# A change to a kernel

A Trainium2 kernel in Tile for eight cores. Each change is traced through the code before it is run; then its result is given, and at the end why.

## The inputs

From the reference program:

~~~python
kernel_name = 'mk_prb_d1_jaxref_r8_8cc22e'
~~~

The reference program's inputs, by name, type and shape, before any split over the cores:

~~~text
L0_attn_x: bfloat16 [32, 256, 128]
L0_attn_Wq: bfloat16 [128, 128]
L0_attn_Wk: bfloat16 [128, 128]
L0_attn_Wv: bfloat16 [128, 256]
L0_attn_Wg: bfloat16 [128, 256]
L0_attn_Wgk: bfloat16 [128, 4]
L0_attn_bgk: bfloat16 [4]
L0_attn_Wo: bfloat16 [256, 128]
L0_attn_gnorm_w: bfloat16 [64]
L0_ffn_gate_w: bfloat16 [128, 8]
L0_ffn_w1: bfloat16 [8, 128, 512]
L0_ffn_b1: bfloat16 [8, 512]
L0_ffn_w2: bfloat16 [8, 512, 128]
L0_ffn_b2: bfloat16 [8, 128]
~~~

## The kernel

This version passes the check below.

~~~python
import ml_dtypes
import numpy as np
from concourse import mybir, bass
from concourse.libnrt import (TRN2_NUM_CORES_PER_NODE, PhysicalAddress,
                              get_dma_mask_from_physical, logical_to_physical_core_id)
from concourse.kernels.custom_comms.operand import DstId, remote_transfer
BF = mybir.dt.bfloat16
F16 = mybir.dt.float16
F32 = mybir.dt.float32
I32 = mybir.dt.int32
U16 = mybir.dt.uint16
ACTF = mybir.ActivationFunctionType
ALU = mybir.AluOpType
AX = mybir.AxisListType
ENG = mybir.EngineType
NB = 4
NJ = 8
CAP = 192
NSLOT = 8 * CAP
BIG = 1e30
def input_shard_spec():
    return {"L0_attn_x": (("core_a", "core_b", "hbm"), None, None)}
def _routes(node):
    table = {}
    for lg in range(TRN2_NUM_CORES_PER_NODE):
        ps = logical_to_physical_core_id(lg, node, trn_type="TRN2")
        p0 = logical_to_physical_core_id(lg - lg % 8, node, trn_type="TRN2")
        table[ps] = (lg % 8, p0, get_dma_mask_from_physical(ps, p0))
    return table
def _bf_consts():
    i = np.arange(128)
    u, t = i[:, None], i[None, :]
    parts = {
        "ident": np.eye(128),
        "cm": np.eye(128) - 1.0 / 128.0,
        "lt": (u < t) * 1.0,
        "gt": (u > t) * 1.0,
        "le": (u <= t) * 1.0,
        "bigi": -BIG * np.eye(128),
        "blk": ((u // 64) == (t // 64)) / 64.0,
        "sel16": ((u % 16) == (t % 16)) * 1.0,
        "ec": (i[:, None] == 0) * CAP * np.tile(np.arange(8), 8)[None, :],
    }
    off, cols = {}, []
    n = 0
    for k, v in parts.items():
        off[k] = (n, v.shape[1])
        n += v.shape[1]
        cols.append(v)
    return np.concatenate(cols, 1).astype(ml_dtypes.bfloat16), off
def _f_consts():
    p = np.arange(128)[:, None]
    jj = np.arange(8)[None, :]
    e = np.arange(8)
    parts = {
        "tok": 256.0 * (jj // 2) + 2 * p + (jj % 2),
        "tie": np.tile(8.0 - e, 8)[None, :].repeat(128, 0),
        "q16": np.arange(16)[None, :].repeat(128, 0),
        "c96": np.arange(96)[None, :].repeat(128, 0),
        "g8": (p // 16 == np.arange(8)[None, :]) * 1.0,
    }
    off, cols = {}, []
    n = 0
    for k, v in parts.items():
        off[k] = (n, v.shape[1])
        n += v.shape[1]
        cols.append(v.astype(np.float32))
    return np.ascontiguousarray(np.concatenate(cols, 1).astype(np.float32)), off
def kernel(tc, ins, outs):
    nc = tc.nc
    out = outs[0]
    x = ins["L0_attn_x"]
    bf_np, bf_off = _bf_consts()
    f_np, f_off = _f_consts()
    bf_tab = nc.inline_tensor(bf_np, name="bf_tab")
    NA = 384
    f_tab = nc.inline_tensor(f_np, name="f_tab")
    V, S, P, T = nc.vector, nc.scalar, nc.gpsimd, nc.tensor
    mm = nc.tensor.matmul
    with tc.sbuf_pool(name="sb", bufs=1) as sb, tc.sbuf_pool(name="wk", bufs=2) as wk, \
            tc.psum_pool(name="ps", bufs=2) as pp, \
            tc.manual_schedule(engines={ENG.PE, ENG.Activation, ENG.DVE, ENG.Pool}):
        def ps(shape, dt, name, tag):
            return pp.tile(shape, dt, name=name, tag=tag, bufs={"d": 2, "a": 4, "o": 1, "r": 1}[tag])
        def sbt(shape, dt, name):
            return sb.tile(shape, dt, name=name)
        def bc(ap, n):
            return ap.unsqueeze(2).to_broadcast([128, ap.shape[1], n])
        xt = sbt([128, NB, 2, 128], BF, "xt")
        cb = sbt([128, bf_np.shape[1]], BF, "cb")
        cf = sbt([128, f_np.shape[1]], F32, "cf")
        def C(k):
            o, n = bf_off[k]
            return cb[:, o:o + n]
        def CF(k):
            o, n = f_off[k]
            return cf[:, o:o + n]
        def ldx(eng, b):
            eng.dma_start(out=xt[:, b], in_=x[b].rearrange("(p j) d -> p j d", j=2))
        gw = sbt([128, 8], BF, "gw")
        wq = sbt([128, 128], BF, "wq")
        wk_ = sbt([128, 128], BF, "wk_")
        wv = sbt([128, 256], BF, "wv")
        wg = sbt([128, 256], BF, "wg")
        wgk = sbt([128, 4], BF, "wgk")
        wo = sbt([128, 2, 128], BF, "wo")
        bgk = sbt([128, 4], F32, "bgk")
        gn = sbt([128, 1], F32, "gn")
        b1p = sbt([128, 512], BF, "b1p")
        b2p = sbt([128, 128], BF, "b2p")
        b1c = sbt([128, 8, 2], BF, "b1c")
        b1f = sbt([128, 8, 2], F32, "b1f")
        w1 = sbt([128, 8, 512], BF, "w1")
        w2 = sbt([128, 8, 4, 128], BF, "w2")
        ones = sbt([128, 128], BF, "ones")
        epsc = sbt([128, 1], F32, "epsc")
        aq = sbt([128, NJ, 128], F16, "aq")
        sel16 = sbt([128, 128], F16, "sel16")
        P.memset(epsc[:], 1e-5)
        P.memset(b1p[:], 0.0)
        P.memset(b2p[:], 0.0)
        P.memset(ones[:], 1.0)
        dum = sbt([128, 512], BF, "dum")
        V.memset(dum[:], 0.0)
        V.memset(aq[:], 0.0)
        def warm(n, tag="d"):
            if n:
                w_ps = ps([128, 512], F32, "warm", tag)
                for _ in range(n):
                    mm(w_ps[:], lhsT=dum[:, 0:128], rhs=dum[:], start=True, stop=True)
        warm(6)
        xv = x.rearrange("b (p j) d -> p b (j d)", j=2)
        xtv = xt[:].rearrange("p b j d -> p b (j d)")
        nc.sync.dma_start(out=xtv[:, 0:2], in_=xv[:, 0:2])
        S.dma_start(out=xtv[:, 2:4], in_=xv[:, 2:4])
        nc.sync.dma_start(out=cb[:, 0:NA], in_=bf_tab[:, 0:NA])
        S.dma_start(out=gw[:], in_=ins["L0_ffn_gate_w"][:, :])
        S.preload_act_table_set("natural_log_exp_and_others")
        P.dma_start(out=bgk[:], in_=ins["L0_attn_bgk"][:].partition_broadcast(128))
        nc.sync.dma_start(out=wgk[:], in_=ins["L0_attn_Wgk"][:, :])
        nc.sync.dma_start(out=cf[:], in_=f_tab[:, :])
        nc.sync.dma_start(out=wq[:], in_=ins["L0_attn_Wq"][:, :])
        nc.sync.dma_start(out=wk_[:], in_=ins["L0_attn_Wk"][:, :])
        nc.sync.dma_start(out=cb[:, NA:], in_=bf_tab[:, NA:])
        nc.sync.dma_start(out=wv[:], in_=ins["L0_attn_Wv"][:, :])
        nc.sync.dma_start(out=wg[:], in_=ins["L0_attn_Wg"][:, :])
        P.dma_start(out=b1c[:], in_=ins["L0_ffn_b1"].rearrange("e (f c) -> f e c", c=4)[:, :, 2:4])
        for hh in range(2):
            P.dma_start(out=gn[64 * hh:64 * hh + 64, :], in_=ins["L0_attn_gnorm_w"].rearrange("(p o) -> p o", o=1))
        nc.sync.dma_start(out=wo[:], in_=ins["L0_attn_Wo"].rearrange("(c p) d -> p c d", p=128))
        nc.sync.dma_start(out=b1p[0:8, :], in_=ins["L0_ffn_b1"][:, :])
        nc.sync.dma_start(out=b2p[0:8, :], in_=ins["L0_ffn_b2"][:, :])
        for q in range(2):
            s = slice(4 * q, 4 * q + 4)
            nc.sync.dma_start(out=w1[:, s], in_=ins["L0_ffn_w1"][s].rearrange("e d f -> d e f"))
            nc.sync.dma_start(out=w2[:, s], in_=ins["L0_ffn_w2"][s].rearrange("e (p c) d -> p e c d", c=4))
        recv = sbt([128, 8, NB, 256], BF, "recv")
        osb = sbt([128, NB, 256], BF, "osb")
        st = sbt([128, NJ, 6], F32, "st")
        mv = sbt([128, NJ, 2], F32, "mv")
        rstd = sbt([128, NJ], F32, "rstd")
        lnv = sbt([128, NJ], F32, "lnv")
        nmr = sbt([128, NJ], F32, "nmr")
        xn = sbt([128, NJ, 128], BF, "xn")
        xnT = sbt([128, NB, 256], BF, "xnT")
        xnf = xnT[:].rearrange("p a b -> p (a b)")
        xT = sbt([128, NJ, 128], BF, "xT")
        xT_ps = ps([128, NJ, 128], BF, "xT_ps", "o")
        xnT_ps = ps([128, NJ, 128], BF, "xnT_ps", "d")
        ghi = sbt([128, 8], BF, "ghi")
        glo = sbt([128, 8], BF, "glo")
        groups = [(0, 3), (3, 6), (6, 8)]
        ytg = [sbt([128, (hi - lo) * CAP + 2], BF, f"yT{lo}") for lo, hi in groups]
        cmg = [sbt([128, 66], U16, f"cm{g}") for g in range(3)]
        for g, (lo, hi) in enumerate(groups):
            P.memset(ytg[g][:, 0:1], 0.0)
            P.memset(ytg[g][:, (hi - lo) * CAP + 1:(hi - lo) * CAP + 2], 0.0)
            P.memset(cmg[g][:, 64:66], 0)
        def stats(q):
            for jj in range(4 * q, 4 * q + 4):
                V.bn_stats(out=st[:, jj, :], in_=xt[:, jj // 2, jj % 2, :])
                T.transpose(out=xT_ps[:, jj, :], in_=xt[:, jj // 2, jj % 2, :], identity=C("ident"))
            for jj in range(4 * q, 4 * q + 4):
                V.bn_aggr(out=mv[:, jj, :], in_=st[:, jj, :])
            js = slice(4 * q, 4 * q + 4)
            S.activation(out=lnv[:, js], in_=mv[:, js, 1], func=ACTF.Ln, bias=epsc[:])
            S.activation(out=rstd[:, js], in_=lnv[:, js], func=ACTF.Exp, scale=-0.5)
            S.copy(out=xT[:, js, :], in_=xT_ps[:, js, :])
        def norm(q):
            js = slice(4 * q, 4 * q + 4)
            V.scalar_tensor_tensor(out=nmr[:, js], in0=mv[:, js, 0], scalar=-1.0, in1=rstd[:, js],
                                   op0=ALU.mult, op1=ALU.mult)
            for i, eng in enumerate((V, P, "a", V)):
                jj = 4 * q + (0, 2, 3, 1)[i]
                xin = xt[:, jj // 2, jj % 2, :]
                if eng == "a":
                    S.activation(out=xn[:, jj, :], in_=xin, func=ACTF.Identity,
                                 scale=rstd[:, jj:jj + 1], bias=nmr[:, jj:jj + 1])
                else:
                    eng.tensor_scalar(out=xn[:, jj, :], in0=xin, scalar1=rstd[:, jj:jj + 1],
                                      scalar2=nmr[:, jj:jj + 1], op0=ALU.mult, op1=ALU.add)
        def xnt(q):
            for jj in range(4 * q, 4 * q + 4):
                T.transpose(out=xnT_ps[:, jj, :], in_=xn[:, jj, :], identity=C("ident"))
            for b in (2 * q, 2 * q + 1):
                S.copy(out=xnT[:, b, :].rearrange("d (p j) -> d j p", j=2), in_=xnT_ps[:, 2 * b:2 * b + 2, :])
        stats(0)
        stats(1)
        cg_ps = ps([128, 8], F32, "cg_ps", "r")
        mm(cg_ps[:], lhsT=C("cm"), rhs=gw[:], start=True, stop=True)
        norm(0)
        V.tensor_copy(out=ghi[:], in_=cg_ps[:])
        V.tensor_tensor(out=glo[:], in0=cg_ps[:], in1=ghi[:], op=ALU.subtract)
        xnt(0)
        warm(2, "a")
        lg_ps = ps([128, NJ, 8], F32, "lg_ps", "r")
        for jj in range(NJ):
            mm(lg_ps[:, jj, :], lhsT=xT[:, jj, :], rhs=ghi[:], start=True, stop=False)
            mm(lg_ps[:, jj, :], lhsT=xT[:, jj, :], rhs=glo[:], start=False, stop=True)
        norm(1)
        mx = sbt([128, NJ], F32, "mx")
        V.tensor_reduce(out=mx[:], in_=lg_ps[:], axis=AX.X, op=ALU.max)
        lm = sbt([128, NJ, 8], F32, "lm")
        V.tensor_tensor(out=lm[:], in0=lg_ps[:], in1=bc(mx[:], 8), op=ALU.subtract)
        warm(1, "a")
        xnt(1)
        warm(2, "a")
        sc = sbt([128, NJ, 8], F32, "sc")
        V.scalar_tensor_tensor(out=sc[:].rearrange("p a b -> p (a b)"), in0=lm[:].rearrange("p a b -> p (a b)"),
                               scalar=0.0, in1=CF("tie"), op0=ALU.is_equal, op1=ALU.mult)
        m2 = sbt([128, NJ], F32, "m2")
        V.tensor_reduce(out=m2[:], in_=sc[:], axis=AX.X, op=ALU.max)
        oh = sbt([128, NJ, 8], BF, "oh")
        V.tensor_tensor(out=oh[:], in0=sc[:], in1=bc(m2[:], 8), op=ALU.is_equal)
        ohf = oh[:].rearrange("p a b -> p (a b)")
        lim = sbt([128, NJ], F32, "lim")
        V.tensor_scalar(out=lim[:], in0=m2[:], scalar1=float(-CAP), scalar2=float(9 * CAP), op0=ALU.mult, op1=ALU.add)
        gk_ps = ps([128, 8, 4], F32, "gk_ps", "d")
        for tt in range(8):
            mm(gk_ps[:, tt, :], lhsT=xnf[:, 128 * tt:128 * tt + 128], rhs=wgk[:], start=True, stop=True)
        rk_ps = ps([128, NJ * 8], F32, "rk_ps", "r")
        mm(rk_ps[:], lhsT=C("lt"), rhs=ohf, start=True, stop=False, skip_group_check=True)
        for k in range(1, NJ):
            mm(rk_ps[:, 8 * k:], lhsT=ones[:], rhs=ohf[:, 0:64 - 8 * k], start=False, stop=False,
               skip_group_check=True)
        mm(rk_ps[:], lhsT=ones[:], rhs=C("ec"), start=False, stop=True, skip_group_check=True)
        z = sbt([128, 8, 4], F32, "z")
        V.tensor_tensor(out=z[:], in0=gk_ps[:], in1=bgk[:].unsqueeze(1).to_broadcast([128, 8, 4]), op=ALU.add)
        za = sbt([128, 32], F32, "za")
        zf = z[:].rearrange("p a b -> p (a b)")
        V.scalar_tensor_tensor(out=za[:], in0=zf, scalar=-1.0, in1=zf, op0=ALU.mult, op1=ALU.min)
        S.activation(out=za[:], in_=za[:], func=ACTF.Exp)
        S.activation(out=za[:], in_=za[:], func=ACTF.Ln, bias=1.0)
        rke = sbt([128, NJ, 8], F32, "rke")
        V.tensor_tensor(out=rke[:], in0=rk_ps[:].rearrange("p (a b) -> p a b", b=8), in1=oh[:], op=ALU.mult)
        pos = sbt([128, NJ], F32, "pos")
        V.tensor_reduce(out=pos[:], in_=rke[:], axis=AX.X, op=ALU.add)
        ovf = sbt([128, NJ], F32, "ovf")
        V.tensor_tensor(out=ovf[:], in0=pos[:], in1=lim[:], op=ALU.is_ge)
        posi = sbt([128, NJ], I32, "posi")
        V.scalar_tensor_tensor(out=posi[:], in0=ovf[:], scalar=4096.0, in1=pos[:], op0=ALU.mult, op1=ALU.add)
        gs = sbt([128, 8, 4], F32, "gs")
        V.scalar_tensor_tensor(out=gs[:].rearrange("p a b -> p (a b)"), in0=zf, scalar=0.0, in1=za[:],
                               op0=ALU.min, op1=ALU.subtract)
        gb = sbt([128, 2, NB, 4], BF, "gb")
        V.tensor_copy(out=gb[:], in_=gs[:].rearrange("p (b t) h -> p t b h", t=2))
        ngb = sbt([128, 2, NB, 4], BF, "ngb")
        V.tensor_scalar(out=ngb[:], in0=gb[:], scalar1=-1.0, scalar2=None, op0=ALU.mult)
        P.tensor_copy(out=sel16[:], in_=C("sel16"))
        qT = sbt([128, 1024], BF, "qT")
        kT = sbt([128, 1024], BF, "kT")
        v = sbt([128, 8, 256], BF, "v")
        wos = sbt([128, 2, 128], BF, "wos")
        def proj_qk(hf, keng):
            cs = slice(512 * hf, 512 * hf + 512)
            q_ps = ps([128, 512], F32, "q_ps", "a")
            mm(q_ps[:], lhsT=wq[:], rhs=xnf[:, cs], start=True, stop=True)
            S.activation(out=qT[:, cs], in_=q_ps[:], func=ACTF.Copy, scale=float(32 ** -0.5))
            k_ps = ps([128, 512], F32, "k_ps", "a")
            mm(k_ps[:], lhsT=wk_[:], rhs=xnf[:, cs], start=True, stop=True)
            keng(out=kT[:, cs], in_=k_ps[:])
        def proj_v(b, veng):
            v_ps = ps([128, 2, 256], F32, "v_ps", "a")
            for i in range(2):
                tt = 2 * b + i
                mm(v_ps[:, i, :], lhsT=xnf[:, 128 * tt:128 * tt + 128], rhs=wv[:], start=True, stop=True)
            veng(out=v[:, 2 * b:2 * b + 2, :], in_=v_ps[:])
        def decay(b):
            d = wk.tile([128, 3, 4, 128], BF, name="d", tag="d", bufs=3)
            gt4 = C("gt").unsqueeze(1).to_broadcast([128, 4, 128])
            for i in range(3):
                d_ps = ps([128, 4, 128], F32, "d_ps", "d")
                mm(d_ps[:], lhsT=C("gt"), rhs=bc(gb[:, i // 2, b], 128), start=True, stop=False,
                   skip_group_check=True)
                if i != 1:
                    mm(d_ps[:], lhsT=C("bigi"), rhs=gt4, start=False, stop=False, skip_group_check=True)
                for h in range(4):
                    gsrc, cst = (gb, "le") if i == 1 else (ngb, "gt")
                    mm(d_ps[:, h], lhsT=gsrc[:, (i + 1) // 2, b, h:h + 1].to_broadcast([128, 128]), rhs=C(cst),
                       start=False, stop=True, skip_group_check=True)
                S.activation(out=d[:, i], in_=d_ps[:], func=ACTF.Exp, scale=1.0 / 16.0)
            return d
        def scores(b, d):
            t0, t1 = 256 * b, 256 * b + 128
            p = wk.tile([128, 4, 384], BF, name="p", tag="p")
            for pr in range(2):
                a_ps = [ps([128, 384], F32, "a_ps", "a") for _ in range(2)]
                for c0, kk in ((0, t0), (256, t1)):
                    for i in range(2):
                        hp = slice(64 * pr + 32 * i, 64 * pr + 32 * i + 32)
                        n = 256 if c0 == 0 else 128
                        mm(a_ps[i][:, c0:c0 + n], lhsT=kT[hp, kk:kk + 128], rhs=qT[hp, kk:kk + n],
                           start=True, stop=True)
                for i in range(2):
                    V.tensor_tensor(out=p[:, 2 * pr + i].rearrange("s (i t) -> s i t", i=3),
                                    in0=a_ps[i][:].rearrange("s (i t) -> s i t", i=3), in1=d[:, :, 2 * pr + i, :],
                                    op=ALU.mult)
            return p
        osv, sqs = {}, {}
        def values(b, p):
            o_ps = ps([128, 2, 256], F32, "o_ps", "o")
            for pr in range(2):
                for h in (2 * pr, 2 * pr + 1):
                    m = 64 * (h % 2)
                    mm(o_ps[m:m + 64, pr, :], lhsT=v[:, 2 * b, 64 * h:64 * h + 64], rhs=p[:, h, 0:256],
                       start=True, stop=False, skip_group_check=True)
                for h in (2 * pr, 2 * pr + 1):
                    m = 64 * (h % 2)
                    mm(o_ps[m:m + 64, pr, 128:256], lhsT=v[:, 2 * b + 1, 64 * h:64 * h + 64],
                       rhs=p[:, h, 256:384], start=False, stop=True, skip_group_check=True)
            osv[b] = sbt([128, 2, 256], BF, f"osv{b}")
            S.copy(out=osv[b][:], in_=o_ps[:])
            sqs[b] = sbt([128, 2, 256], BF, f"sq{b}")
            if b == NB - 1:
                S.activation(out=sqs[b][:], in_=o_ps[:], func=ACTF.Square)
            else:
                P.tensor_tensor(out=sqs[b][:], in0=osv[b][:], in1=osv[b][:], op=ALU.mult)
        def rms(b):
            m_ps = ps([128, 2, 2, 2], F32, "m_ps", "r")
            for t in range(2):
                for c in range(2):
                    mm(m_ps[:, t, c, :], lhsT=sqs[b][:, c, 128 * t:128 * t + 128], rhs=C("blk")[:, 0:128:64],
                       start=True, stop=True)
            rl = wk.tile([128, 8], F32, name="rl", tag="rl")
            rs = wk.tile([128, 2, 2, 2], BF, name="rs", tag="rs")
            S.activation(out=rl[:], in_=m_ps[:].rearrange("p a b c -> p (a b c)"), func=ACTF.Ln, bias=epsc[:])
            S.activation(out=rs[:].rearrange("p a b c -> p (a b c)"), in_=rl[:], func=ACTF.Exp, scale=-0.5)
            return rs
        def rms_apply(b, rs):
            r_ps = ps([128, 2, 256], F32, "r_ps", "r")
            for t in range(2):
                for c in range(2):
                    for i in range(2):
                        mm(r_ps[64 * i:64 * i + 64, c, 128 * t:128 * t + 128],
                           lhsT=rs[:, t, c, i:i + 1].to_broadcast([128, 64]), rhs=C("ident"), start=True, stop=True)
            V.tensor_tensor(out=osv[b][:], in0=osv[b][:], in1=r_ps[:], op=ALU.mult)
        def route_a():
            pq = sbt([128, NJ], I32, "pq")
            V.tensor_scalar(out=pq[:], in0=posi[:], scalar1=15, scalar2=None, op0=ALU.bitwise_and)
            pc = sbt([128, NJ], I32, "pc")
            V.tensor_scalar(out=pc[:], in0=posi[:], scalar1=4, scalar2=None, op0=ALU.logical_shift_right)
            aqs = aq[:, :, 0:16]
            V.tensor_tensor(out=aqs, in0=CF("q16").unsqueeze(1).to_broadcast([128, NJ, 16]), in1=bc(pq[:], 16),
                            op=ALU.is_equal)
            bq = sbt([128, NJ, 96], F16, "bq")
            V.tensor_tensor(out=bq[:], in0=CF("c96").unsqueeze(1).to_broadcast([128, NJ, 96]), in1=bc(pc[:], 96),
                            op=ALU.is_equal)
            V.tensor_tensor(out=aqs, in0=aqs, in1=bc(CF("tok"), 16), op=ALU.mult)
            return aq, bq
        def route_b(bq):
            inv_ps = ps([128, 96], F32, "inv_ps", "r")
            for jj in range(NJ):
                mm(inv_ps[:], lhsT=aq[:, jj, :], rhs=bq[:, jj, :], start=(jj == 0), stop=(jj == NJ - 1))
            inv0 = sbt([128, 96], F16, "inv0")
            V.tensor_copy(out=inv0[:], in_=inv_ps[:])
            return inv0
        xsT = sbt([128, NSLOT], BF, "xsT")
        def route_c(inv0):
            inr_ps = ps([128, 96], F32, "inr_ps", "r")
            mm(inr_ps[:], lhsT=sel16[:], rhs=inv0[:], start=True, stop=True)
            inv = sbt([128, 96], U16, "inv")
            V.tensor_copy(out=inv[:], in_=inr_ps[:])
            for q in range(2):
                P.indirect_copy(xsT[:, 768 * q:768 * q + 768], xnf, inv[:, 48 * q:48 * q + 48], True)
        ssum = sbt([128, NJ], F32, "ssum")
        ew = sbt([128, NJ], F32, "ew")
        b2T = sbt([128, 8], F32, "b2T")
        def weights():
            V.tensor_tensor(out=lm[:], in0=lm[:], in1=bc(rstd[:], 8), op=ALU.mult)
            S.activation(out=lm[:], in_=lm[:], func=ACTF.Exp)
            V.tensor_scalar(out=wos[:], in0=wo[:], scalar1=gn[:], scalar2=None, op0=ALU.mult)
            V.tensor_reduce(out=ssum[:], in_=lm[:], axis=AX.X, op=ALU.add)
            V.reciprocal(out=ew[:], in_=ssum[:])
        def combine_index():
            pg = sbt([128, NJ, 8], F16, "pg")
            V.tensor_tensor(out=pg[:], in0=CF("g8").unsqueeze(1).to_broadcast([128, NJ, 8]), in1=bc(posi[:], 8),
                            op=ALU.mult)
            cmb_ps = ps([128, 72], F32, "cmb_ps", "r")
            mm(cmb_ps[:, 0:64], lhsT=sel16[:], rhs=pg[:].rearrange("p a b -> p (a b)"), start=True, stop=True)
            mm(cmb_ps[:, 64:72], lhsT=b2p[:], rhs=C("ident")[:, 0:8], start=True, stop=True)
            cmb = sbt([128, 64], F32, "cmb")
            V.tensor_copy(out=cmb[:], in_=cmb_ps[:, 0:64])
            V.tensor_copy(out=b2T[:], in_=cmb_ps[:, 64:72])
            V.tensor_copy(out=b1f[:], in_=b1c[:])
            cmf = [sbt([128, 64], F32, f"cmf{g}") for g in range(3)]
            for g, (lo, hi) in enumerate(groups):
                V.tensor_scalar(out=cmf[g][:], in0=cmb[:], scalar1=float(1 - lo * CAP), scalar2=0.0, op0=ALU.add,
                                op1=ALU.max)
            for g, (lo, hi) in enumerate(groups):
                V.tensor_scalar(out=cmg[g][:, 0:64], in0=cmf[g][:], scalar1=float((hi - lo) * CAP + 1), scalar2=None,
                                op0=ALU.min)
        proj_qk(0, S.copy)
        d0 = decay(0)
        proj_v(0, S.copy)
        p0 = scores(0, d0)
        aq, bq = route_a()
        d1 = decay(1)
        proj_v(1, S.copy)
        inv0 = route_b(bq)
        values(0, p0)
        route_c(inv0)
        p1 = scores(1, d1)
        d2 = decay(2)
        r0 = rms(0)
        proj_qk(1, V.tensor_copy)
        weights()
        proj_v(2, S.copy)
        values(1, p1)
        rms_apply(0, r0)
        p2 = scores(2, d2)
        d3 = decay(3)
        r1 = rms(1)
        proj_v(3, S.copy)
        values(2, p2)
        rms_apply(1, r1)
        p3 = scores(3, d3)
        combine_index()
        r2 = rms(2)
        values(3, p3)
        rms_apply(2, r2)
        hts = {}
        def expert_up(e):
            xe = xsT[:, CAP * e:CAP * e + CAP]
            hT = wk.tile([128, 4, CAP], BF, name="hT", tag="hT", bufs=3)
            for q in range(2):
                h_ps = ps([128, 2, 256], F32, "h_ps", "a")
                for i in range(2):
                    c = 2 * q + i
                    if q == 0:
                        mm(h_ps[:, i, 0:CAP], lhsT=b1p[:].rearrange("r (f c) -> r c f", c=4)[:, c, :],
                           rhs=C("ident")[:, e:e + 1].to_broadcast([128, CAP]), start=True, stop=False)
                    mm(h_ps[:, i, 0:CAP], lhsT=w1[:, e, :].rearrange("d (f c) -> d c f", c=4)[:, c, :],
                       rhs=xe, start=(q == 1), stop=True)
                hts[e, q] = h_ps
            hts[e] = hT
        def expert_act(e):
            hT = hts[e]
            S.activation(out=hT[:, 0:2, :], in_=hts[e, 0][:, :, 0:CAP], func=ACTF.Gelu)
            for i in range(2):
                S.activation(out=hT[:, 2 + i, :], in_=hts[e, 1][:, i, 0:CAP], func=ACTF.Gelu, bias=b1f[:, e, i:i + 1])
        ygs = {}
        def expert_down(e):
            g = [i for i, (lo, hi) in enumerate(groups) if lo <= e < hi][0]
            y_ps = ps([128, CAP], F32, "y_ps", "d")
            for c in range(4):
                mm(y_ps[:], lhsT=w2[:, e, c, :], rhs=hts[e][:, c, :], start=(c == 0), stop=(c == 3))
            r = 1 + CAP * (e - groups[g][0])
            V.tensor_scalar(out=ytg[g][:, r:r + CAP], in0=y_ps[:], scalar1=b2T[:, e:e + 1],
                            scalar2=None, op0=ALU.add)
            if e + 1 == groups[g][1]:
                for hf in range(2):
                    yg = sbt([128, 520], BF, f"yg{g}{hf}")
                    P.indirect_copy(yg[:, 0:516], ytg[g][:], cmg[g][:, 32 * hf:32 * hf + 33], True)
                    ygs[g, hf] = yg
        expert_up(0)
        r3 = rms(3)
        expert_act(0)
        expert_up(1)
        expert_act(1)
        rms_apply(3, r3)
        expert_down(0)
        for e in range(2, 8):
            expert_up(e)
            expert_act(e)
            expert_down(e - 1)
        sgs, wps = {}, {}
        def gate(b):
            g_ps = ps([128, 2, 256], F32, "g_ps", "a")
            for c in range(2):
                mm(g_ps[:, c, :], lhsT=wg[:, 128 * c:128 * c + 128], rhs=xnT[:, b, :], start=True, stop=True)
            sgs[b] = wk.tile([128, 2, 256], BF, name="sg", tag="sg", bufs=4)
            S.activation(out=sgs[b][:], in_=g_ps[:], func=ACTF.Silu)
        def gated(b):
            V.tensor_tensor(out=osv[b][:], in0=osv[b][:], in1=sgs[b][:], op=ALU.mult)
            wps[b] = ps([128, 2, 128], F32, "w_ps", "a")
            for j in range(2):
                mm(wps[b][:, j, :], lhsT=xT[:, 2 * b + j, :], rhs=C("ident"), start=True, stop=False)
                for c in range(2):
                    mm(wps[b][:, j, :], lhsT=osv[b][:, c, :].rearrange("f (p j) -> f j p", j=2)[:, j, :],
                       rhs=wos[:, c, :], start=False, stop=(c == 1))
        def combine(b):
            yt_ps = ps([128, 2, 128], F32, "yt_ps", "or"[b % 2])
            ys = wk.tile([128, 2, 128], F32, name="ys", tag="ys")
            for j in range(2):
                o = 256 * (b % 2) + 128 * j
                for g in range(3):
                    mm(yt_ps[:, j, :], lhsT=ygs[g, b // 2][:, o:o + 128], rhs=C("ident"), start=(g == 0), stop=(g == 2))
            for j in range(2):
                jj = 2 * b + j
                if b % 2:
                    V.tensor_scalar(out=ys[:, j, :], in0=yt_ps[:, j, :], scalar1=ew[:, jj:jj + 1], scalar2=None,
                                    op0=ALU.mult)
                else:
                    S.activation(out=ys[:, j, :], in_=yt_ps[:, j, :], func=ACTF.Copy, scale=ew[:, jj:jj + 1])
            V.tensor_tensor(out=osb[:, b].rearrange("p (j d) -> p j d", j=2), in0=wps[b][:], in1=ys[:], op=ALU.add)
        gate(0)
        gate(1)
        expert_down(7)
        gate(2)
        gated(0)
        gated(1)
        combine(0)
        gate(3)
        gated(2)
        combine(1)
        gated(3)
        combine(2)
        combine(3)
        same = _routes(0) == _routes(1)
        ov = out.rearrange("(r b) (p j) d -> b p r (j d)", b=NB, j=2)
        with tc.collective(replica_groups=[list(range(8))], shared_outs=[recv[:]], sems=NB) as cc:
            for b in range(NB):
                for arm in tc.SwitchCoreId([ENG.Pool, ENG.SP], n=TRN2_NUM_CORES_PER_NODE if same else 512):
                    rt = _routes(arm.node_id_4 & 1)
                    rank, p0, mask = rt[arm.pa.phys]
                    if rank == 0:
                        if b == 0:
                            cc.wait_entry_barrier(synchronizes=[recv[:, 1:8, bb] for bb in range(NB)])
                        tot = sum(bin(m).count("1") for (r, p, m) in rt.values() if p == arm.pa.phys and r != 0)
                        cc.wait_inc(cc.sems[b], tot, acquire=[recv[:, 1:8, b]])
                        nc.sync.dma_start(out=ov[b, :, 0], in_=osb[:, b])
                        nc.sync.dma_start(out=ov[b, :, 1:8], in_=recv[:, 1:8, b])
                    else:
                        pa = PhysicalAddress.from_phys(p0)
                        cc.remote_dma_fused([remote_transfer(
                            dst_ids=[DstId(rid=pa.rid, pnc=pa.pnc)], dma_engine_mask=mask,
                            remote_sem=cc.sems[b].sem, src=osb[:, b], dst=recv[:, rank, b])])
~~~

## The check

Each version is built for the chip and then run in the instruction-level simulator with its race detector on. The run must end, and the outputs must be finite and agree with the reference within bounds. A version can fail by a data race, a semaphore race, a deadlock, NaN or inf, wrong values, a read of memory that it has not written, or a refusal by the build. The simulator fills memory that was never written with NaN and refuses most reads of bytes that still belong to an earlier tile. Tile gives a tile its slot at its first write; tiles of one tag take their slots in the order in which the code first writes them, while other ready work may be reordered; a deadlock over slots is found when the kernel is built. The race detector takes semaphore waits and drains, with what follows from them, as order. Queue order serves between TensorE's matmuls and transposes, except in the row-tile case below; on another engine it does not order a compute instruction's write after an earlier compute instruction's read, whatever the distance. It also counts as data races, when nothing orders them, two engines on one PSUM bank and 32-partition quadrant, reads included; two matmuls from different row tiles of one tiling mode into one bank and quadrant; and two Pool instructions in which different Q7 cores both read or both write the same 16 partitions, the cores being counted from each operand's start partition. A wait on an engine's compute instruction covers its earlier compute instructions. Most reads of SBUF or PSUM bytes last written under another tensor's name are refused, padding included.

## Change 1, to the kernel above

~~~diff
--- before.py
+++ after.py
@@ -120,33 +120,26 @@
         P.memset(b1p[:], 0.0)
         P.memset(b2p[:], 0.0)
         P.memset(ones[:], 1.0)
-        dum = sbt([128, 512], BF, "dum")
-        V.memset(dum[:], 0.0)
         V.memset(aq[:], 0.0)
-        def warm(n, tag="d"):
-            if n:
-                w_ps = ps([128, 512], F32, "warm", tag)
-                for _ in range(n):
-                    mm(w_ps[:], lhsT=dum[:, 0:128], rhs=dum[:], start=True, stop=True)
-        warm(6)
         xv = x.rearrange("b (p j) d -> p b (j d)", j=2)
         xtv = xt[:].rearrange("p b j d -> p b (j d)")
         nc.sync.dma_start(out=xtv[:, 0:2], in_=xv[:, 0:2])
         S.dma_start(out=xtv[:, 2:4], in_=xv[:, 2:4])
         nc.sync.dma_start(out=cb[:, 0:NA], in_=bf_tab[:, 0:NA])
-        S.dma_start(out=gw[:], in_=ins["L0_ffn_gate_w"][:, :])
+        S.dma_start(out=wgk[:], in_=ins["L0_attn_Wgk"][:, :])
         S.preload_act_table_set("natural_log_exp_and_others")
         P.dma_start(out=bgk[:], in_=ins["L0_attn_bgk"][:].partition_broadcast(128))
-        nc.sync.dma_start(out=wgk[:], in_=ins["L0_attn_Wgk"][:, :])
-        nc.sync.dma_start(out=cf[:], in_=f_tab[:, :])
         nc.sync.dma_start(out=wq[:], in_=ins["L0_attn_Wq"][:, :])
         nc.sync.dma_start(out=wk_[:], in_=ins["L0_attn_Wk"][:, :])
         nc.sync.dma_start(out=cb[:, NA:], in_=bf_tab[:, NA:])
         nc.sync.dma_start(out=wv[:], in_=ins["L0_attn_Wv"][:, :])
+        P.dma_start(out=gw[:], in_=ins["L0_ffn_gate_w"][:, :])
+        nc.sync.dma_start(out=cf[:], in_=f_tab[:, :])
         nc.sync.dma_start(out=wg[:], in_=ins["L0_attn_Wg"][:, :])
-        P.dma_start(out=b1c[:], in_=ins["L0_ffn_b1"].rearrange("e (f c) -> f e c", c=4)[:, :, 2:4])
+        nc.sync.dma_start(out=b1c[:], in_=ins["L0_ffn_b1"].rearrange("e (f c) -> f e c", c=4)[:, :, 2:4])
         for hh in range(2):
-            P.dma_start(out=gn[64 * hh:64 * hh + 64, :], in_=ins["L0_attn_gnorm_w"].rearrange("(p o) -> p o", o=1))
+            nc.sync.dma_start(out=gn[64 * hh:64 * hh + 64, :],
+                              in_=ins["L0_attn_gnorm_w"].rearrange("(p o) -> p o", o=1))
         nc.sync.dma_start(out=wo[:], in_=ins["L0_attn_Wo"].rearrange("(c p) d -> p c d", p=128))
         nc.sync.dma_start(out=b1p[0:8, :], in_=ins["L0_ffn_b1"][:, :])
         nc.sync.dma_start(out=b2p[0:8, :], in_=ins["L0_ffn_b2"][:, :])
@@ -165,8 +158,6 @@
         xnT = sbt([128, NB, 256], BF, "xnT")
         xnf = xnT[:].rearrange("p a b -> p (a b)")
         xT = sbt([128, NJ, 128], BF, "xT")
-        xT_ps = ps([128, NJ, 128], BF, "xT_ps", "o")
-        xnT_ps = ps([128, NJ, 128], BF, "xnT_ps", "d")
         ghi = sbt([128, 8], BF, "ghi")
         glo = sbt([128, 8], BF, "glo")
         groups = [(0, 3), (3, 6), (6, 8)]
@@ -176,16 +167,17 @@
             P.memset(ytg[g][:, 0:1], 0.0)
             P.memset(ytg[g][:, (hi - lo) * CAP + 1:(hi - lo) * CAP + 2], 0.0)
             P.memset(cmg[g][:, 64:66], 0)
-        def stats(q):
-            for jj in range(4 * q, 4 * q + 4):
+        def bn(jjs):
+            for jj in jjs:
                 V.bn_stats(out=st[:, jj, :], in_=xt[:, jj // 2, jj % 2, :])
-                T.transpose(out=xT_ps[:, jj, :], in_=xt[:, jj // 2, jj % 2, :], identity=C("ident"))
-            for jj in range(4 * q, 4 * q + 4):
+        def aggr(jjs):
+            for jj in jjs:
                 V.bn_aggr(out=mv[:, jj, :], in_=st[:, jj, :])
+        def rsq(q):
             js = slice(4 * q, 4 * q + 4)
             S.activation(out=lnv[:, js], in_=mv[:, js, 1], func=ACTF.Ln, bias=epsc[:])
             S.activation(out=rstd[:, js], in_=lnv[:, js], func=ACTF.Exp, scale=-0.5)
-            S.copy(out=xT[:, js, :], in_=xT_ps[:, js, :])
+        xnT_ps = {}
         def norm(q):
             js = slice(4 * q, 4 * q + 4)
             V.scalar_tensor_tensor(out=nmr[:, js], in0=mv[:, js, 0], scalar=-1.0, in1=rstd[:, js],
@@ -199,73 +191,87 @@
                 else:
                     eng.tensor_scalar(out=xn[:, jj, :], in0=xin, scalar1=rstd[:, jj:jj + 1],
                                       scalar2=nmr[:, jj:jj + 1], op0=ALU.mult, op1=ALU.add)
+            xnT_ps[q] = ps([128, 4, 128], BF, "xnT_ps", "a")
+            for i in range(4):
+                T.transpose(out=xnT_ps[q][:, i, :], in_=xn[:, 4 * q + i, :], identity=C("ident"))
         def xnt(q):
-            for jj in range(4 * q, 4 * q + 4):
-                T.transpose(out=xnT_ps[:, jj, :], in_=xn[:, jj, :], identity=C("ident"))
-            for b in (2 * q, 2 * q + 1):
-                S.copy(out=xnT[:, b, :].rearrange("d (p j) -> d j p", j=2), in_=xnT_ps[:, 2 * b:2 * b + 2, :])
-        stats(0)
-        stats(1)
-        cg_ps = ps([128, 8], F32, "cg_ps", "r")
-        mm(cg_ps[:], lhsT=C("cm"), rhs=gw[:], start=True, stop=True)
-        norm(0)
-        V.tensor_copy(out=ghi[:], in_=cg_ps[:])
-        V.tensor_tensor(out=glo[:], in0=cg_ps[:], in1=ghi[:], op=ALU.subtract)
-        xnt(0)
-        warm(2, "a")
-        lg_ps = ps([128, NJ, 8], F32, "lg_ps", "r")
-        for jj in range(NJ):
-            mm(lg_ps[:, jj, :], lhsT=xT[:, jj, :], rhs=ghi[:], start=True, stop=False)
-            mm(lg_ps[:, jj, :], lhsT=xT[:, jj, :], rhs=glo[:], start=False, stop=True)
-        norm(1)
-        mx = sbt([128, NJ], F32, "mx")
-        V.tensor_reduce(out=mx[:], in_=lg_ps[:], axis=AX.X, op=ALU.max)
+            for i, eng in enumerate((S.copy, V.tensor_copy)):
+                b = 2 * q + i
+                eng(out=xnT[:, b, :].rearrange("d (p j) -> d j p", j=2), in_=xnT_ps[q][:, 2 * i:2 * i + 2, :])
+        gb = sbt([128, 2, NB, 4], BF, "gb")
+        def decay_logits(q):
+            gk_ps = ps([128, 4, 4], F32, "gk_ps", "o")
+            for i in range(4):
+                tt = 4 * q + i
+                mm(gk_ps[:, i, :], lhsT=xnf[:, 128 * tt:128 * tt + 128], rhs=wgk[:], start=True, stop=True)
+            z = sbt([128, 4, 4], F32, f"z{q}")
+            V.tensor_tensor(out=z[:], in0=gk_ps[:], in1=bgk[:].unsqueeze(1).to_broadcast([128, 4, 4]), op=ALU.add)
+            za = sbt([128, 16], F32, f"za{q}")
+            zf = z[:].rearrange("p a b -> p (a b)")
+            V.scalar_tensor_tensor(out=za[:], in0=zf, scalar=-1.0, in1=zf, op0=ALU.mult, op1=ALU.min)
+            S.activation(out=za[:], in_=za[:], func=ACTF.Exp)
+            S.activation(out=za[:], in_=za[:], func=ACTF.Ln, bias=1.0)
+            return z, za
+        def decay_gates(q, z, za):
+            V.scalar_tensor_tensor(out=gb[:, :, 2 * q:2 * q + 2, :], in0=z[:].rearrange("p (b t) h -> p t b h", t=2),
+                                   scalar=0.0, in1=za[:].rearrange("p (b t h) -> p t b h", b=2, t=2),
+                                   op0=ALU.min, op1=ALU.subtract)
+        gm = {}
+        def gmul(b, eng):
+            gm[b] = sbt([128, 2, 4, 128], BF, f"gm{b}")
+            for t in range(2):
+                eng.tensor_tensor(out=gm[b][:, t], in0=C("le").unsqueeze(1).to_broadcast([128, 4, 128]),
+                                  in1=bc(gb[:, t, b], 128), op=ALU.mult)
+        def rawT(q):
+            x_ps = ps([128, 4, 128], BF, "xT_ps", "a")
+            for i in range(4):
+                jj = 4 * q + i
+                T.transpose(out=x_ps[:, i, :], in_=xt[:, jj // 2, jj % 2, :], identity=C("ident"))
+            S.copy(out=xT[:, 4 * q:4 * q + 4, :], in_=x_ps[:])
+        def center_gate():
+            cg_ps = ps([128, 8], F32, "cg_ps", "r")
+            mm(cg_ps[:], lhsT=C("cm"), rhs=gw[:], start=True, stop=True)
+            V.tensor_copy(out=ghi[:], in_=cg_ps[:])
+            V.tensor_tensor(out=glo[:], in0=cg_ps[:], in1=ghi[:], op=ALU.subtract)
         lm = sbt([128, NJ, 8], F32, "lm")
-        V.tensor_tensor(out=lm[:], in0=lg_ps[:], in1=bc(mx[:], 8), op=ALU.subtract)
-        warm(1, "a")
-        xnt(1)
-        warm(2, "a")
-        sc = sbt([128, NJ, 8], F32, "sc")
-        V.scalar_tensor_tensor(out=sc[:].rearrange("p a b -> p (a b)"), in0=lm[:].rearrange("p a b -> p (a b)"),
-                               scalar=0.0, in1=CF("tie"), op0=ALU.is_equal, op1=ALU.mult)
-        m2 = sbt([128, NJ], F32, "m2")
-        V.tensor_reduce(out=m2[:], in_=sc[:], axis=AX.X, op=ALU.max)
         oh = sbt([128, NJ, 8], BF, "oh")
-        V.tensor_tensor(out=oh[:], in0=sc[:], in1=bc(m2[:], 8), op=ALU.is_equal)
         ohf = oh[:].rearrange("p a b -> p (a b)")
         lim = sbt([128, NJ], F32, "lim")
-        V.tensor_scalar(out=lim[:], in0=m2[:], scalar1=float(-CAP), scalar2=float(9 * CAP), op0=ALU.mult, op1=ALU.add)
-        gk_ps = ps([128, 8, 4], F32, "gk_ps", "d")
-        for tt in range(8):
-            mm(gk_ps[:, tt, :], lhsT=xnf[:, 128 * tt:128 * tt + 128], rhs=wgk[:], start=True, stop=True)
-        rk_ps = ps([128, NJ * 8], F32, "rk_ps", "r")
-        mm(rk_ps[:], lhsT=C("lt"), rhs=ohf, start=True, stop=False, skip_group_check=True)
-        for k in range(1, NJ):
-            mm(rk_ps[:, 8 * k:], lhsT=ones[:], rhs=ohf[:, 0:64 - 8 * k], start=False, stop=False,
-               skip_group_check=True)
-        mm(rk_ps[:], lhsT=ones[:], rhs=C("ec"), start=False, stop=True, skip_group_check=True)
-        z = sbt([128, 8, 4], F32, "z")
-        V.tensor_tensor(out=z[:], in0=gk_ps[:], in1=bgk[:].unsqueeze(1).to_broadcast([128, 8, 4]), op=ALU.add)
-        za = sbt([128, 32], F32, "za")
-        zf = z[:].rearrange("p a b -> p (a b)")
-        V.scalar_tensor_tensor(out=za[:], in0=zf, scalar=-1.0, in1=zf, op0=ALU.mult, op1=ALU.min)
-        S.activation(out=za[:], in_=za[:], func=ACTF.Exp)
-        S.activation(out=za[:], in_=za[:], func=ACTF.Ln, bias=1.0)
-        rke = sbt([128, NJ, 8], F32, "rke")
-        V.tensor_tensor(out=rke[:], in0=rk_ps[:].rearrange("p (a b) -> p a b", b=8), in1=oh[:], op=ALU.mult)
-        pos = sbt([128, NJ], F32, "pos")
-        V.tensor_reduce(out=pos[:], in_=rke[:], axis=AX.X, op=ALU.add)
-        ovf = sbt([128, NJ], F32, "ovf")
-        V.tensor_tensor(out=ovf[:], in0=pos[:], in1=lim[:], op=ALU.is_ge)
         posi = sbt([128, NJ], I32, "posi")
-        V.scalar_tensor_tensor(out=posi[:], in0=ovf[:], scalar=4096.0, in1=pos[:], op0=ALU.mult, op1=ALU.add)
-        gs = sbt([128, 8, 4], F32, "gs")
-        V.scalar_tensor_tensor(out=gs[:].rearrange("p a b -> p (a b)"), in0=zf, scalar=0.0, in1=za[:],
-                               op0=ALU.min, op1=ALU.subtract)
-        gb = sbt([128, 2, NB, 4], BF, "gb")
-        V.tensor_copy(out=gb[:], in_=gs[:].rearrange("p (b t) h -> p t b h", t=2))
-        ngb = sbt([128, 2, NB, 4], BF, "ngb")
-        V.tensor_scalar(out=ngb[:], in0=gb[:], scalar1=-1.0, scalar2=None, op0=ALU.mult)
+        def logits():
+            lg_ps = ps([128, NJ, 8], F32, "lg_ps", "r")
+            for jj in range(NJ):
+                mm(lg_ps[:, jj, :], lhsT=xT[:, jj, :], rhs=ghi[:], start=True, stop=False)
+                mm(lg_ps[:, jj, :], lhsT=xT[:, jj, :], rhs=glo[:], start=False, stop=True)
+            return lg_ps
+        def choose(lg_ps):
+            mx = sbt([128, NJ], F32, "mx")
+            V.tensor_reduce(out=mx[:], in_=lg_ps[:], axis=AX.X, op=ALU.max)
+            V.tensor_tensor(out=lm[:], in0=lg_ps[:], in1=bc(mx[:], 8), op=ALU.subtract)
+            sc = sbt([128, NJ, 8], F32, "sc")
+            V.scalar_tensor_tensor(out=sc[:].rearrange("p a b -> p (a b)"), in0=lm[:].rearrange("p a b -> p (a b)"),
+                                   scalar=0.0, in1=CF("tie"), op0=ALU.is_equal, op1=ALU.mult)
+            m2 = sbt([128, NJ], F32, "m2")
+            V.tensor_reduce(out=m2[:], in_=sc[:], axis=AX.X, op=ALU.max)
+            V.tensor_tensor(out=oh[:], in0=sc[:], in1=bc(m2[:], 8), op=ALU.is_equal)
+            V.tensor_scalar(out=lim[:], in0=m2[:], scalar1=float(-CAP), scalar2=float(9 * CAP), op0=ALU.mult,
+                            op1=ALU.add)
+        def ranks():
+            rk_ps = ps([128, NJ * 8], F32, "rk_ps", "r")
+            mm(rk_ps[:], lhsT=C("lt"), rhs=ohf, start=True, stop=False, skip_group_check=True)
+            for k in range(1, NJ):
+                mm(rk_ps[:, 8 * k:], lhsT=ones[:], rhs=ohf[:, 0:64 - 8 * k], start=False, stop=False,
+                   skip_group_check=True)
+            mm(rk_ps[:], lhsT=ones[:], rhs=C("ec"), start=False, stop=True, skip_group_check=True)
+            return rk_ps
+        def slots(rk_ps):
+            rke = sbt([128, NJ, 8], F32, "rke")
+            V.tensor_tensor(out=rke[:], in0=rk_ps[:].rearrange("p (a b) -> p a b", b=8), in1=oh[:], op=ALU.mult)
+            pos = sbt([128, NJ], F32, "pos")
+            V.tensor_reduce(out=pos[:], in_=rke[:], axis=AX.X, op=ALU.add)
+            ovf = sbt([128, NJ], F32, "ovf")
+            V.tensor_tensor(out=ovf[:], in0=pos[:], in1=lim[:], op=ALU.is_ge)
+            V.scalar_tensor_tensor(out=posi[:], in0=ovf[:], scalar=4096.0, in1=pos[:], op0=ALU.mult, op1=ALU.add)
         P.tensor_copy(out=sel16[:], in_=C("sel16"))
         qT = sbt([128, 1024], BF, "qT")
         kT = sbt([128, 1024], BF, "kT")
@@ -290,14 +296,12 @@
             gt4 = C("gt").unsqueeze(1).to_broadcast([128, 4, 128])
             for i in range(3):
                 d_ps = ps([128, 4, 128], F32, "d_ps", "d")
-                mm(d_ps[:], lhsT=C("gt"), rhs=bc(gb[:, i // 2, b], 128), start=True, stop=False,
-                   skip_group_check=True)
-                if i != 1:
-                    mm(d_ps[:], lhsT=C("bigi"), rhs=gt4, start=False, stop=False, skip_group_check=True)
-                for h in range(4):
-                    gsrc, cst = (gb, "le") if i == 1 else (ngb, "gt")
-                    mm(d_ps[:, h], lhsT=gsrc[:, (i + 1) // 2, b, h:h + 1].to_broadcast([128, 128]), rhs=C(cst),
-                       start=False, stop=True, skip_group_check=True)
+                if i == 1:
+                    mm(d_ps[:], lhsT=C("gt"), rhs=bc(gb[:, 0, b], 128), start=True, stop=False)
+                    mm(d_ps[:], lhsT=ones[:], rhs=gm[b][:, 1], start=False, stop=True)
+                else:
+                    mm(d_ps[:], lhsT=C("bigi"), rhs=gt4, start=True, stop=False)
+                    mm(d_ps[:], lhsT=C("gt"), rhs=gm[b][:, i // 2], start=False, stop=True)
                 S.activation(out=d[:, i], in_=d_ps[:], func=ACTF.Exp, scale=1.0 / 16.0)
             return d
         def scores(b, d):
@@ -409,26 +413,52 @@
             for g, (lo, hi) in enumerate(groups):
                 V.tensor_scalar(out=cmg[g][:, 0:64], in0=cmf[g][:], scalar1=float((hi - lo) * CAP + 1), scalar2=None,
                                 op0=ALU.min)
-        proj_qk(0, S.copy)
+        bn(range(0, 4))
+        aggr(range(0, 4))
+        rsq(0)
+        bn((4, 5))
+        norm(0)
+        bn((6, 7))
+        aggr(range(4, 8))
+        xnt(0)
+        rsq(1)
+        z0, za0 = decay_logits(0)
+        proj_qk(0, V.tensor_copy)
+        decay_gates(0, z0, za0)
+        gmul(0, V)
+        norm(1)
+        gmul(1, P)
         d0 = decay(0)
+        xnt(1)
         proj_v(0, S.copy)
+        z1, za1 = decay_logits(1)
         p0 = scores(0, d0)
+        decay_gates(1, z1, za1)
+        gmul(2, P)
+        rawT(0)
+        center_gate()
+        d1 = decay(1)
+        rawT(1)
+        proj_v(1, V.tensor_copy)
+        lg = logits()
+        values(0, p0)
+        gmul(3, P)
+        p1 = scores(1, d1)
+        choose(lg)
+        d2 = decay(2)
+        rk = ranks()
+        slots(rk)
+        proj_qk(1, V.tensor_copy)
         aq, bq = route_a()
-        d1 = decay(1)
-        proj_v(1, S.copy)
+        proj_v(2, S.copy)
+        r0 = rms(0)
+        values(1, p1)
         inv0 = route_b(bq)
-        values(0, p0)
+        p2 = scores(2, d2)
         route_c(inv0)
-        p1 = scores(1, d1)
-        d2 = decay(2)
-        r0 = rms(0)
-        proj_qk(1, V.tensor_copy)
+        rms_apply(0, r0)
+        d3 = decay(3)
         weights()
-        proj_v(2, S.copy)
-        values(1, p1)
-        rms_apply(0, r0)
-        p2 = scores(2, d2)
-        d3 = decay(3)
         r1 = rms(1)
         proj_v(3, S.copy)
         values(2, p2)
@@ -436,8 +466,8 @@
         p3 = scores(3, d3)
         combine_index()
         r2 = rms(2)
+        rms_apply(2, r2)
         values(3, p3)
-        rms_apply(2, r2)
         hts = {}
         def expert_up(e):
             xe = xsT[:, CAP * e:CAP * e + CAP]
@@ -490,42 +520,58 @@
                 mm(g_ps[:, c, :], lhsT=wg[:, 128 * c:128 * c + 128], rhs=xnT[:, b, :], start=True, stop=True)
             sgs[b] = wk.tile([128, 2, 256], BF, name="sg", tag="sg", bufs=4)
             S.activation(out=sgs[b][:], in_=g_ps[:], func=ACTF.Silu)
+        wpair, ypair = {}, {}
+        def residual(b):
+            if b % 2 == 0:
+                wpair[b // 2] = ps([128, 2, 2, 128], F32, "w_ps", "d")
+            for j in range(2):
+                mm(wpair[b // 2][:, b % 2, j, :], lhsT=xT[:, 2 * b + j, :], rhs=C("ident"), start=(b % 2 + j == 0),
+                   stop=False, skip_group_check=True)
         def gated(b):
             V.tensor_tensor(out=osv[b][:], in0=osv[b][:], in1=sgs[b][:], op=ALU.mult)
-            wps[b] = ps([128, 2, 128], F32, "w_ps", "a")
             for j in range(2):
-                mm(wps[b][:, j, :], lhsT=xT[:, 2 * b + j, :], rhs=C("ident"), start=True, stop=False)
                 for c in range(2):
-                    mm(wps[b][:, j, :], lhsT=osv[b][:, c, :].rearrange("f (p j) -> f j p", j=2)[:, j, :],
-                       rhs=wos[:, c, :], start=False, stop=(c == 1))
-        def combine(b):
-            yt_ps = ps([128, 2, 128], F32, "yt_ps", "or"[b % 2])
-            ys = wk.tile([128, 2, 128], F32, name="ys", tag="ys")
+                    mm(wpair[b // 2][:, b % 2, j, :], lhsT=osv[b][:, c, :].rearrange("f (p j) -> f j p", j=2)[:, j, :],
+                       rhs=wos[:, c, :], start=False, stop=(c == 1), skip_group_check=True)
+        def combine(b, eng):
+            if b % 2 == 0:
+                ypair[b // 2] = ps([128, 2, 2, 128], F32, "yt_ps", "or"[b // 2])
+            yt_ps = ypair[b // 2][:, b % 2]
+            ys = wk.tile([128, 2, 128], F32, name="ys", tag="ys", bufs=4)
             for j in range(2):
                 o = 256 * (b % 2) + 128 * j
                 for g in range(3):
                     mm(yt_ps[:, j, :], lhsT=ygs[g, b // 2][:, o:o + 128], rhs=C("ident"), start=(g == 0), stop=(g == 2))
             for j in range(2):
                 jj = 2 * b + j
-                if b % 2:
+                if eng is V:
                     V.tensor_scalar(out=ys[:, j, :], in0=yt_ps[:, j, :], scalar1=ew[:, jj:jj + 1], scalar2=None,
                                     op0=ALU.mult)
                 else:
                     S.activation(out=ys[:, j, :], in_=yt_ps[:, j, :], func=ACTF.Copy, scale=ew[:, jj:jj + 1])
-            V.tensor_tensor(out=osb[:, b].rearrange("p (j d) -> p j d", j=2), in0=wps[b][:], in1=ys[:], op=ALU.add)
+            return ys
+        def emit(b, ys):
+            V.tensor_tensor(out=osb[:, b].rearrange("p (j d) -> p j d", j=2), in0=wpair[b // 2][:, b % 2], in1=ys[:],
+                            op=ALU.add)
         gate(0)
         gate(1)
         expert_down(7)
         gate(2)
+        gate(3)
+        for b in range(NB):
+            residual(b)
         gated(0)
         gated(1)
-        combine(0)
-        gate(3)
+        ys0 = combine(0, V)
+        emit(0, ys0)
         gated(2)
-        combine(1)
+        ys1 = combine(1, V)
+        emit(1, ys1)
         gated(3)
-        combine(2)
-        combine(3)
+        ys2 = combine(2, S)
+        ys3 = combine(3, S)
+        emit(2, ys2)
+        emit(3, ys3)
         same = _routes(0) == _routes(1)
         ov = out.rearrange("(r b) (p j) d -> b p r (j d)", b=NB, j=2)
         with tc.collective(replica_groups=[list(range(8))], shared_outs=[recv[:]], sems=NB) as cc:
~~~

### Trace

1. The hunks in order:
   - The warm-up matmuls and `dum` go. The loads of `gw`, `wgk`, `cf`, `b1c` and `gn` move between queues.
   - `xT_ps` (tag "o") and the shared `xnT_ps` (tag "d") become half-size bf16 tiles on tag "a".
   - `stats` splits into `bn`, `aggr` and `rsq`. `norm` now also transposes, and `xnt` copies on S and V.
   - The decay logits run per half on tag "o". `gb` is written directly by a `scalar_tensor_tensor`, while `gs` and `ngb` go.
   - New `gm0..3` hold `le` times the gate, and `decay` uses two matmuls per bank.
   - Routing becomes functions, and the top-level order changes.
   - The tail has `wpair` (tag "d") and `ypair` (tags "o", "r"), and `ys` has four buffers.

2. Does `decay` keep its value? The old i=0 gave sum over u>s of gb minus sum over u>t, plus -BIG where s>t. The new one contracts `gt[u,s]` with `le[u,t]*gb[u]`, which is the sum over s<u<=t. For s>t that sum is empty and the mask stands. For i=1, `ones` with `gm[b][:, 1]` gives the sum over u<=t of gb1, as `le` did before. For i=2, `i // 2` is 1, matching the old gate and `ngb` index. Products by 0 or 1 are exact in bf16, so `gm` adds no rounding.

3. Are the accumulation flags sound there? Each `d_ps` is 4*128*4 = 2048 bytes, one bank. The first matmul covers all 512 columns with `start=True`; the second covers the same columns without it. One group is open, so no other group's bits are cleared.

4. Who writes each moved read?
   - `xn` 0..3 is written by V, V, P, S before the transposes.
   - `xnf` columns 0:512 are batches 0 and 1, written by `xnt(0)` before `decay_logits(0)` and `proj_qk(0)`.
   - Columns 512:1024 come from `xnt(1)`, before `decay_logits(1)`, and `proj_qk(1)` is later.
   - `xT` is filled by `rawT(0)` and `rawT(1)` before `logits()`.
   - `ghi` and `glo` come from `center_gate()`, also before it.
   - `gb` for batches 2 and 3 is written before `gmul(2, P)` and `gmul(3, P)`, and each `gmul` precedes its `decay`.
   - `C("le")` lies past column 384, in the second `cb` load.
   All are written under the same names.

5. Can `xnT_ps[q]`, read by S and V, collide in its bank? Both copies read one tensor, and Tile gives two engines on one bank of a tensor an order.

6. Does a slot cycle arise on PE?
   - Tag "r", one slot: cg, lg, rk, m0, inv, inr, r_ps0, m1, r_ps1, cmb, m2, r_ps2, m3, r_ps3, `ypair[1]`. `lg_ps` is read by `choose(lg)` before `ranks()`, and `rk_ps` by `slots(rk)` before `rms(0)`. Every tile has its last reader traced before the next first write.
   - Tag "o": gk halves, o_ps 0..3, `ypair[0]`, all likewise.
   - Tag "d": after `expert_down(7)` only `wpair[0]` and `wpair[1]` take it, one per slot.
   - Tag "a": readers follow each tile directly, and four gates fit four slots.
   No cycle forms.

7. Does `wpair` lose a partial sum? One pair is 2*2*128*4 = 2048 bytes. Only `b % 2 + j == 0` has `start=True`: for pair 0 that is batch 0, j=0; batch 0 j=1 and batch 1 find clear bits and overwrite. The Trainium skill's PSUM page gives this as a working idiom for disjoint columns. Later `gated` matmuls have no start and add. `residual(2)` clears the other bank only.

8. `ypair` has a start per j and per batch within one bank. Each three-matmul group ends before the next starts, so a cleared bit hurts no open sum. `combine(1)` writes the bank V has been reading for batch 0; Tile's same-bank tracking orders it. `emit` has one PSUM input, `wpair`, and an SBUF `ys`. That pairing is legal.

9. `rs` has two buffers: `r2` reuses `r0`'s slot after `rms_apply(0, r0)`, and `r3` reuses `r1`'s after `rms_apply(1, r1)`. SBUF growth is 4*2048 bytes for `gm` plus small tiles; there is room to spare.

10. Is the new `decay_gates` operand legal for its instruction? The line gives `out=gb[:, :, 2 * q:2 * q + 2, :]`, `in0=z[:].rearrange("p (b t) h -> p t b h", t=2)` and a matching `za` view. Free shape is (t,b,h) = (2,2,4). The output has steps 16, 4, 1, so b and h merge into a run of 8, leaving two dims. `z` and `za` have steps 4, 8, 1: t and b do not merge in that order, nor b with h, as 4 elements are not 8. That leaves three free dims. Swapping t and b globally makes the inputs contiguous but gives the output steps 4, 16, 1, again three. No order brings all operands to two.

11. Is there room for three? On the Trainium skill's page on DVE scalar operands, the layout of three 3-D patterns, `s3s3d3_tt`, has no immediates. With 4 bytes of address and 2-byte steps and counts, a 3-D pattern takes 16 bytes, and three take 48 of the 64. `scalar_tensor_tensor` carries three tensors and also `scalar=0.0`, so it needs another layout, by size one with fewer dims. Every other `scalar_tensor_tensor` here (`nmr`, `sc`, `za`, `posi`) has one free dim. The old code did the permutation in a `tensor_copy`, a two-tensor instruction. The exact layout for this opcode is not stated, so the refusal is likely rather than proved.

12. The `gmul` operands are two free dims on a plain `tensor_tensor`, which the three-tensor layout holds. Pool reads SBUF only there.

13. Weighing: values, PSUM flags, slots and first writes all close. The one open place is the three-free-dim `scalar_tensor_tensor` in `decay_gates`, met at the build on every schedule. The forecast is a build refusal over that operand, held with moderate confidence; if that layout is accepted, the version should pass.

Verdict before the run: the build refuses it (chance of passing: 47 in 100).

### Result

The version was refused by the build.

~~~text
ValueError: only gpsimd can initiate dmas that cast (dtypes that differ, or float32r to float32r), but attempted to cast in_=AP(tensor=DRamTensorHandle(name='L0_attn_gnorm_w', shape=VecI64([64]), dtype=dt.bfloat16, base_partition=0, manual_sbuf_range=None, manual_base_name=None, donated_from=None), offset=0, ap=[[1, 64], [1, 1]], const_val=None, runtime_checks=(), dep_tracking_offset=None) to out=AP(tensor=Tile(name='gn_116', shape=VecI64([128, 1]), dtype=dt.float32, base_partition=0, manual_sbuf_range=None, manual_base_name=None, donated_from=None), offset=0, ap=[[1, 64], [1, 1]], const_val=None, runtime_checks=(), dep_tracking_offset=None)
~~~

## Trying a fix

The message says that only gpsimd may start a DMA that casts, and names `L0_attn_gnorm_w`, bfloat16 with 64 elements, as the source and `gn`, float32 of shape [128, 1], as the destination. Change 1 moved the two loads of the `for hh in range(2)` loop from `P.dma_start` to `nc.sync.dma_start`, while `gn` stayed `F32`. The first of them is refused. The Trainium skill's page on DMA gives casting to the software path alone. The repair has to return both halves to Pool; a bfloat16 `gn` would need a further copy. Of the other moved loads, `gw`, `wgk` and `b1c` are BF tiles, `b1p` takes `L0_ffn_b1` on sync in the passing kernel, and `cf` matches its float32 table. `bgk`, also float32, is still loaded from Pool.

~~~diff
--- before.py
+++ after.py
@@ -139,6 +139,6 @@
         nc.sync.dma_start(out=b1c[:], in_=ins["L0_ffn_b1"].rearrange("e (f c) -> f e c", c=4)[:, :, 2:4])
         for hh in range(2):
-            nc.sync.dma_start(out=gn[64 * hh:64 * hh + 64, :],
-                              in_=ins["L0_attn_gnorm_w"].rearrange("(p o) -> p o", o=1))
+            P.dma_start(out=gn[64 * hh:64 * hh + 64, :],
+                        in_=ins["L0_attn_gnorm_w"].rearrange("(p o) -> p o", o=1))
         nc.sync.dma_start(out=wo[:], in_=ins["L0_attn_Wo"].rearrange("(c p) d -> p c d", p=128))
         nc.sync.dma_start(out=b1p[0:8, :], in_=ins["L0_ffn_b1"][:, :])
~~~

Both halves of `gn` are again loaded by the queue that may cast, as in the passing kernel, and their reader `weights()` comes much later. No tile or PSUM slot is added. The refusal came early in the build, so it may hide another: the three free dims of `scalar_tensor_tensor` in `decay_gates` have not been reached, and neither has the new slot order. That operand is the main risk; the remaining order and flags appear sound, so a pass is somewhat more likely than not. Chance of passing: 64 in 100.

The patched version was refused by the build.

~~~text
AssertionError: scalar_tensor_tensor: in0 lowers to [[16, 128], [4, 2], [8, 2], [1, 4]], which has 3 free dimensions of more than one element; the compiler back end takes at most two besides the partition dimension (contiguous dimensions merge: slice or rearrange the operand so that they do, or issue one scalar_tensor_tensor per outer index) (the compiler back end: "ScalarTensorTensor instruction requires 2D or 3D inputs")
~~~

### A second try, on top of the first

The first fault is gone: both `gn` loads pass, and the build now reaches a refusal they hid, the operand suspected in steps 10 and 11. The message says that `in0` of a `scalar_tensor_tensor` lowers to free dimensions [4, 2], [8, 2], [1, 4], where at most two may remain. These are t, b and h of `z` in `decay_gates`, with 16 as the partition step; the `za` view has the same shape. Change 1 set this off by writing `gb` directly, where the old kernel permuted `gs` in a `tensor_copy`. A repair must leave each operand two free dimensions. One instruction per t does: both inputs keep b and h with steps 8 and 1, and the output is a run of 8. The other `scalar_tensor_tensor` calls merge to one dimension.

~~~diff
--- before.py
+++ after.py
@@ -214,7 +214,9 @@
             return z, za
         def decay_gates(q, z, za):
-            V.scalar_tensor_tensor(out=gb[:, :, 2 * q:2 * q + 2, :], in0=z[:].rearrange("p (b t) h -> p t b h", t=2),
-                                   scalar=0.0, in1=za[:].rearrange("p (b t h) -> p t b h", b=2, t=2),
-                                   op0=ALU.min, op1=ALU.subtract)
+            for t in range(2):
+                V.scalar_tensor_tensor(out=gb[:, t, 2 * q:2 * q + 2, :],
+                                       in0=z[:].rearrange("p (b t) h -> p t b h", t=2)[:, t], scalar=0.0,
+                                       in1=za[:].rearrange("p (b t h) -> p t b h", b=2, t=2)[:, t],
+                                       op0=ALU.min, op1=ALU.subtract)
         gm = {}
         def gmul(b, eng):
~~~

For each t the inputs are [8, 2], [1, 4] and the output is eight contiguous elements, within the stated limit. The two calls per half write disjoint columns of `gb`, cover all sixteen values and keep the single rounding to bfloat16. Two more Vector instructions add no tile and leave the program order of the readers alone. What remains is a fault beyond this line: a slot deadlock in the new order or a later operand check. The trace of both found nothing, so a pass is likely. Chance of passing: 80 in 100.

The patched version passed the check.

The run confirms that the version builds and passes with both `gn` loads on Pool and `decay_gates` split over t; it was not run on a chip. The patch cures both refusals. It gives up a part of the change, the move of `gn` off Pool, and uses two Vector instructions per half instead of one. The first try is wrong that the repair "has to return both halves to Pool" and that a bfloat16 `gn` "would need a further copy": `gn` is read only as `scalar1` of a Vector `tensor_scalar`, and the Vector engine reads a [P, 1] operand at its own dtype. A `BF` tile for `gn` would therefore remove the cast with both loads on sync; that version was not run. The first try also lists `b1p` and `cf` among the moved loads, but neither changes queue.

## Why change 1 failed

Two build rules decide. A load that casts must be issued by gpsimd, by the first message; here the source is bfloat16 and `gn` is float32. A `scalar_tensor_tensor` operand may keep two free dimensions after merging, by the second message. Before the change, the first held because Pool issued both halves, and the second because `gs` was computed flat and a two-operand `tensor_copy` did the permutation.

On a chip. The build refuses this version, so no program exists and nothing reaches a chip.

The trace in hindsight. Step 13 forecast a build refusal over `decay_gates`, and that fault was real, but the first refusal came from elsewhere. Step 1 listed `gn` among loads that "move between queues", yet no later step compared its dtype with the source or the issuing engine. Step 1 is also wrong about `cf`: that load stays on `nc.sync`, and only its place in the order changes.

Step 13 is false where it says "The one open place is the three-free-dim `scalar_tensor_tensor`". The condition "if that layout is accepted, the version should pass" is false too, since the `gn` copies would still have been refused.

Step 10's input counts hold: the second message prints the steps 4, 8, 1. Step 11 argued from instruction size and left the layout open; the message settles the limit at two free dimensions, but does not bear out the byte count. Step 10 tried reorderings only, while one instruction per t meets the limit.

The patched version passed with the PSUM groups and slot order of steps 3 and 6 to 8 unchanged.

To carry over. When a change moves a DMA from gpsimd to sync or scalar, compare the dtype of the DRAM source with that of the destination tile, for each moved load; one that casts (by the first message, float32r to float32r does too) must stay on gpsimd, or, where the dtypes differ, its tile must take the source's dtype, with a further copy where the readers need the other one. For a `scalar_tensor_tensor`, merge each operand's free dimensions; where more than two remain, slice or rearrange the operand so that they merge, or split the instruction.
